# A change to a kernel

A Trainium2 kernel in raw Bass. Each change is traced through the code before it is run; then its result is given, and at the end why.

## The inputs

From the reference program:

~~~python
kernel_name = 'mk_metaformer_d2_conv_nchw128_r2_36a2cf'
~~~

The reference program's inputs, by name, type and shape:

~~~text
x: float32 [4, 64, 128, 128]
L0_conv_s_ll: float32 [64]
L0_conv_s_lh: float32 [64]
L0_conv_s_hl: float32 [64]
L0_conv_s_hh: float32 [64]
L0_conv_w1: float32 [64, 256]
L0_conv_b1: float32 [64]
L0_conv_w2: float32 [256, 64]
L0_conv_b2: float32 [256]
L0_ffn_gate_w: float32 [32, 64]
L0_ffn_gate_b: float32 [32]
L0_ffn_weight1: float32 [32, 65, 256]
L0_ffn_weight2: float32 [32, 257, 64]
L1_conv_w_ud: float32 [64, 64, 9]
L1_conv_w_du: float32 [64, 64, 9]
L1_conv_w_lr: float32 [64, 64, 9]
L1_conv_w_rl: float32 [64, 64, 9]
L1_ffn_router_w: float32 [64, 8]
L1_ffn_router_b: float32 [8]
L1_ffn_expert_w: float32 [8, 64, 64]
L1_ffn_expert_b: float32 [8, 64]
~~~

## The kernel

This version passes the check below. Parts that the changes do not touch are left out, as marked.

~~~python
import numpy as np
import concourse.bass as bass
from concourse import mybir
from contextlib import ExitStack
F32 = mybir.dt.float32
F32R = mybir.dt.float32r
BF16 = mybir.dt.bfloat16
U32 = mybir.dt.uint32
ACT = mybir.ActivationFunctionType
ALU = mybir.AluOpType
AXX = mybir.AxisListType.X
P = 128
B, C, H, W = 4, 64, 128, 128
HP, WP = H // 2, W // 2
JR = 4
N = JR * W
NG = HP // JR
CHUNKS = NG * B
SLOT = B * HP * WP
TOK = HP * W
E0, HID, K0 = 32, 256, 8
XBUFS = 10
E1 = 8
TAPS = 9
ND = 5
PAD = 8
# ... lines 27 to 32 left out
def wait(engine, sem, count):
    if not isinstance(count, int) or count > 0:
        engine.wait_ge(sem, count)
def settle(engine, sem):
    engine.sem_inc(sem, 1)
def pipelined(engine, step, total, unroll, lag, tail=0, head=1):
# ... lines 39 to 49 left out
class Chain:
    def __init__(self, engine, sem, base=0, count=0):
        self.engine, self.sem, self.base, self.count = engine, sem, base, count
    def __call__(self, instruction):
        self.count += 1
        instruction.then_inc(self.sem, 1)
        self.engine.wait_ge(self.sem, self.base + self.count)
def bcast(ap, axis, count):
    out = ap.unsqueeze(axis)
    shape = list(out.shape)
    shape[axis] = count
    return out.to_broadcast(shape)
class Mem:
    def __init__(self, nc, ctx, phase):
# ... lines 64 to 69 stand in the diff
        return self.ctx.enter_context(self.nc.semaphore(f"{self.phase}_{name}"))
    def sems(self, name, n):
        return [self.sem(f"{name}{i}") for i in range(n)]
MIX_LOADS = 2 + 12 + 1 + 2
def load_mixture(sp, g, a):
    def load(dst, src):
        sp.dma_start(dst, src, allow_slow_non_contiguous=True).then_inc(g.mix_loaded, 16)
# ... lines 77 to 82 left out
class Views:
    def __init__(self, tensor, at):
        self.tensor, self.at = tensor, at
    def take(self, *shape, parts=P):
        n = int(np.prod(shape))
        v = self.tensor[0:parts, self.at:self.at + n]
        self.at += n
        assert self.at <= self.tensor.shape[1]
        if len(shape) == 1:
            return v
        names = "abcde"[:len(shape)]
        sizes = {c: s for c, s in zip(names, shape)}
        return v.rearrange(f"p ({' '.join(names)}) -> p {' '.join(names)}", **sizes)
def setup_block0(nc, g, a):
    with ExitStack() as ctx:
# ... lines 98 to 110 left out
        loaded, ident_ready, const_ready = m.sem("loaded"), m.sem("ident"), m.sem("const")
        turned, gate_blocks, gate_centred = m.sem("turned"), m.sem("gblk"), m.sem("gcen")
        rec_ready, rec_turned, exp_ready, chain, done = (
            m.sem("rec"), m.sem("recT"), m.sem("es"), m.sem("chain"), m.sem("done"))
        g.setup_sems = [loaded, ident_ready, const_ready, turned, gate_blocks, gate_centred, rec_ready, rec_turned,
                        exp_ready, chain, done]
        NL = 2 * 8 + 1 + 4 + 1
        with nc.Block() as block:
            @block.sync
            def _(sp):
                def load(dst, src):
                    sp.dma_start(dst, src, allow_slow_non_contiguous=True).then_inc(loaded, 16)
                for h in range(2):
                    part = slice(h * C, h * C + C)
                    load(w1n[:, :, h], a["w1"].rearrange("o (j c) -> o j c", j=4))
                    load(gwn[:, h], a["gate_w"])
                    load(w2n[part, :, 0:C], a["w2"].rearrange("(j c) o -> c j o", j=4))
                    load(w2n[part, :, C:C + 1], a["b2"].rearrange("(j c o) -> c j o", j=4, o=1))
                    for j, s in enumerate(("s_ll", "s_lh", "s_hl", "s_hh")):
                        load(s4[part, j:j + 1], a[s].rearrange("(c o) -> c o", o=1))
                load(g.b1[0:C], a["b1"].rearrange("(c o) -> c o", o=1))
                for q in range(4):
                    load(g.gate_b[q * E0:q * E0 + E0, :], a["gate_b"].rearrange("(e o) -> e o", o=1))
                load(g.w2bias, a["weight2"][:, HID:HID + 1, :].rearrange("e h o -> e (h o)"))
                sp.wait_ge(loaded, 16 * NL)
            @block.gpsimd
            def _(pool):
                pool.memset(g.ident, 0.0).then_inc(ident_ready, 1)
                pool.wait_ge(ident_ready, 1)
                pool.affine_select(out=g.ident, in_=g.ident, compare_op=ALU.not_equal, fill=1.0,
                                   base=0, pattern=[[-1, P]], channel_multiplier=1).then_inc(ident_ready, 1)
            @block.vector
            def _(dve):
# ... lines 144 to 170 left out
                dve.tensor_tensor(g.Cm[:], g.ident, g.J[:], ALU.subtract).then_inc(const_ready, 1)
                dve.wait_ge(loaded, 16 * NL)
# ... lines 173 to 178 left out
                dve.wait_ge(turned, 1)
# ... lines 180 to 200 left out
            def _(act):
                act.wait_ge(loaded, 16 * NL)
                act.activation(es[:], s4[:], ACT.Exp).then_inc(exp_ready, 1)
            @block.tensor
            def _(pe):
                pe.wait_ge(ident_ready, 2)
                pe.wait_ge(loaded, 16 * NL)
                for j in range(4):
                    pe.transpose(psT[:, j * C:j * C + C], w1n[:, j].rearrange("o h c -> o (h c)"), g.ident[0:C, 0:C])
                pe.transpose(psG[:, 0:E0], gwn[:].rearrange("e h c -> e (h c)"), g.ident[0:E0, 0:E0]).then_inc(turned, 1)
                pe.wait_ge(rec_ready, 1)
                for v in range(2):
                    last = pe.transpose(psB[:, v * P:v * P + P], bcomb[:, v].rearrange("p r c -> p (r c)"), g.ident)
                last.then_inc(rec_turned, 1)
                pe.wait_ge(const_ready, 1)
                pe.wait_ge(gate_blocks, 1)
                pe.matmul(psG[:, 256:256 + 2 * E0], g.Cm[:], gtb[:], start=True, stop=True,
                          ).then_inc(gate_centred, 1)
def wavelet_mixer(nc, g, a):
    AHEAD = 3
    LAG = 5
    PAIRS = CHUNKS // 2
    with ExitStack() as ctx:
        m = Mem(nc, ctx, "wm")
        xc = [m.ps("xc0"), m.ps("xc1")]
# ... lines 226 to 243 left out
        with nc.Block() as block:
# ... lines 245 to 285 left out
            def _(pe):
# ... lines 287 to 318 left out
                def token_centre(c):
                    wait(pe, s["x1"], c + 1)
                    wait(pe, s["tsquared"], c)
                    pe.matmul(tc[:], g.Cm[:], buf(c), start=True, stop=True).then_inc(s["tcentred"], 1)
# ... lines 323 to 350 left out
            def _(act):
                load_ln_exp(nc, act)
                def square(c):
                    wait(act, s["centred"], c + 1)
                    wait(act, s["parts"], c - 1)
                    act.activation(sq[c % 2], xc[c % 2][:], ACT.Square).then_inc(s["squared"], 1)
                def log_of_variance(c):
                    wait(act, s["var"], c + 1)
                    wait(act, s["normed"], c - 1)
# ... lines 360 to 363 left out
                def copy_low(c):
                    wait(act, s["low"], c + 1)
                    wait(act, s["rec"], c - 1)
                    act.activation(lowS[c % 2], tv[:, 0:N // 2], ACT.Identity, bias=g.b1[:]).then_inc(s["low_s"], 1)
# ... lines 368 to 391 left out
            def _(pool):
                def low_of_square(c):
                    wait(pool, s["high"], c + 1)
                    pool.tensor_tensor(sq_lo[:], sq[c % 2], sq_hi[:].bitcast(F32), ALU.subtract).then_inc(s["parts"], 1)
                def low_of_x(c):
                    wait(pool, s["xhigh"], c + 1)
                    wait(pool, s["centred"], c - 1)
                    pool.tensor_tensor(xl[c % 2][:], buf(c), xh[c % 2][:].bitcast(F32), ALU.subtract
                                       ).then_inc(s["xparts"], 1)
                for c in range(2):
                    low_of_x(c)
                for c in steps:
                    if now(c):
                        low_of_square(c)
                    if now(c + 2):
                        low_of_x(c + 2)
            @block.vector
            def _(dve):
                dve.tensor_copy(Cmr[:], g.Cm[:]).then_inc(exact_ready, 1)
# ... lines 411 to 425 left out
                def normalise(c):
                    wait(dve, s["rstd"], c + 1)
                    wait(dve, s["low"], c - 1)
                    dve.tensor_tensor(nn[c % 2], xc[c % 2][:], rr[c % 2], ALU.mult).then_inc(s["normed"], 1)
# ... lines 430 to 433 left out
                def scale_logits(pair):
# ... lines 435 to 437 left out
                    at = p * (TOK + PAD) + k * N
                    dve.tensor_tensor(g.E[:, at:at + N], lg[:], trs, ALU.mult).then_inc(s["glog"], 1)
                def block_top(pair):
                    k, p = divmod(pair, B // 2)
                    at = p * (TOK + PAD) + k * N
# ... lines 443 to 446 left out
                for c in range(CHUNKS + LAG + 1):
# ... lines 448 to 455 left out
                    if c >= 7 and c % 2 == 1:
                        block_top((c - 7) // 2)
                    if now(c - 1):
# ... lines 459 to 464 stand in the diff
        v.take(P), v.take(2 * E0), v.take(E0, B), v.take(1), v.take(K0), v.take(2))
    g.small_at = v.at
def expert_choice(nc, g, a):
    GROUPS = 4
    ROUNDS = E0 // GROUPS
    SHARE = 6 * N
    with ExitStack() as ctx:
        m = Mem(nc, ctx, "ec")
        swapm, sel64, sele, hpc, thr, base = g.swapm, g.sel64, g.sele, g.hpc, g.thr, g.base
        ex = Views(g.X, 0).take(2 * TOK + PAD)
        v = Views(g.X, g.small_at)
        gath, xcg = v.take(2, K0, C), v.take(2, K0, C)
        sqg = gath
        mx, own, oth = v.take(2, 8), v.take(2, 17), v.take(2, 17)
        mg, nb, zt, rz = v.take(2), v.take(2), v.take(2), v.take(2)
# ... lines 480 to 483 left out
        jf = v.take(2, K0)
        mean, var, pooled = v.take(2, K0), v.take(2, K0), v.take(2, C)
        hT = v.take(2, E0 * B)
        hid = g.W1[:, 0:ROUNDS, :]
        idx = m.sb("idx", [P, 2, K0], U32)
        jdx = m.sb("jdx", [P, 2, K0], U32)
# ... lines 490 to 495 stand in the diff
            m.sem(n) for n in ("chain", "swr", "sw", "nb", "exp", "pk", "sw2", "rows", "gath"))
        indexed, vln, vexp, pooled_r, poolT, pT_r, hid_r, hT_r, out_r, oT_r, outT_r, done = (
            m.sem(n) for n in ("mi", "vln", "vexp", "pool", "poolT", "pT", "hid", "hT", "out", "oT", "outT", "dn"))
        hid_s, hid_t, removed, padded_r, shared, mixed = g.setup_sems[2:8]
        pair_of = [g.E[:, 0:TOK], g.E[:, TOK + PAD:2 * TOK + PAD]]
        rest_of = [g.E[:, 0:TOK + PAD], g.E[:, TOK:2 * TOK + PAD]]
        data_of = [ex[:, 0:TOK], ex[:, TOK + PAD:2 * TOK + PAD]]
        padded = [ex[:, 0:TOK + PAD], ex[:, TOK:2 * TOK + PAD]]
# ... lines 504 to 509 stand in the diff
            def _(dve):
                link = Chain(dve, chain)
                dve.memset(pT[C:C + 1], 1.0).then_inc(padded_r, 1)
                for p in range(2):
                    last = dve.max(out=mx[:, p], in_=g.cand[:, p])
# ... lines 515 to 520 left out
                dve.tensor_scalar(nb, nb, g.gate_b[:], None, ALU.add).then_inc(biased, 1)
                for p in range(2):
# ... lines 523 to 526 left out
                    dve.tensor_scalar(rows[:, p], own[:, p, K0:2 * K0], 2.0, base[:, p:p + 1],
                                      ALU.mult, ALU.add).then_inc(rows_ready, 1)
# ... lines 529 to 531 left out
                dve.tensor_scalar(own[:, :, K0:2 * K0], jf, hpc, None, ALU.add).then_inc(packed, 1)
# ... lines 533 to 535 left out
                shape = [P, 2, K0, K0]
# ... lines 537 to 554 left out
                dve.wait_ge(gathered, 16 * 2 * K0)
# ... lines 556 to 570 left out
                dve.tensor_tensor(pair_of[0][:, SHARE:TOK], data_of[0][:, SHARE:TOK], pair_of[0][:, SHARE:TOK],
                                  ALU.subtract).then_inc(done, 1)
                dve.tensor_tensor(pair_of[1], data_of[1], pair_of[1], ALU.subtract).then_inc(done, 1)
                dve.wait_ge(done, 2)
            @block.scalar
            def _(act):
                load_ln_exp(nc, act)
                act.wait_ge(biased, 1)
                for p in range(2):
                    act.activation(own[:, p, 0:K0], mx[:, p], ACT.Exp, bias=nb[:, p:p + 1]).then_inc(exped, 1)
# ... lines 581 to 586 stand in the diff
                act.activation(var, var, ACT.Exp, scale=-0.5).then_inc(vexp, 1)
                act.activation(warm[:], g.eps[:, 0:1], ACT.Gelu)
                act.wait_ge(padded_r, 3)
                act.wait_ge(poolT, 1)
                act.activation(pT[0:C, :, 0:B], psp[0:C, 0:P].rearrange("p (b e) -> p e b", b=B), ACT.Copy
                               ).then_inc(pT_r, 1)
                for r in range(0, ROUNDS, 2):
                    act.wait_ge(hid_r, r + 2)
                    act.activation(hid[:, r:r + 2], psh[:, r * HID:(r + 2) * HID].rearrange("p (r n) -> p r n", r=2),
                                   ACT.Copy).then_inc(hid_s, 1)
                turned = psh[:].rearrange("p (r t j x) -> p t r j x", r=ROUNDS, t=2, j=GROUPS)
# ... lines 598 to 603 left out
                src = psp[0:C, 256:256 + E0 * B].rearrange("p (e a b) -> p a b e", e=E0, a=2)
# ... lines 605 to 608 left out
                for b in range(B):
                    p, b2 = divmod(b, 2)
                    for h in range(2):
                        q = slice((2 * b2 + h) * E0, (2 * b2 + h + 1) * E0)
                        last = act.activation(g.D[q, p, h * C:h * C + C], pst[q, p * C:p * C + C], ACT.Copy,
                                              scale=rz[q, p:p + 1])
                last.then_inc(mixed, 1)
                act.wait_ge(mixed, 1)
            @block.gpsimd
            def _(pool):
# ... lines 619 to 624 stand in the diff
                        pool.indirect_dma_start(
                            out=gath[:, p, i, :], out_offset=None,
# ... lines 627 to 632 stand in the diff
                                   ALU.subtract).then_inc(shared, 1)
                pool.wait_ge(shared, 1)
            @block.tensor
# ... lines 636 to 641 stand in the diff
                pe.wait_ge(pooled_r, 1)
                for p in range(2):
                    last = pe.matmul(psp[0:C, p * 2 * E0:(p + 1) * 2 * E0], pooled[:, p], sel64,
# ... lines 645 to 654 left out
                for r in range(ROUNDS):
                    pe.wait_ge(hid_s, r // 2 + 1)
                    for t in range(2):
                        at = r * HID + t * P
# ... lines 659 to 674 left out
def apply_and_first_scan(nc, g, a):
    BEHIND = 11
    LINES = 128
    PAIRS = CHUNKS // 2
    STEPS = (LINES + BEHIND + 3) // 4
    SWITCH = CHUNKS // 2
    with ExitStack() as ctx:
        m = Mem(nc, ctx, "af")
# ... lines 683 to 689 stand in the diff
        s.update(zip(("hi", "full", "lo", "conv"), g.scan_sems[0][:4]))
        s.update(zip(("high", "parts"), g.setup_sems[0:2]))
        Xv = g.X[:].rearrange("p (s n) -> p s n", s=2)
        Xl = g.X[:].rearrange("p (s b j w) -> p s b j w", s=2, b=B, j=HP)
# ... lines 694 to 699 stand in the diff
            return (sq_late if n >= SWITCH else sq_early)[n % 2]
        def buf(n):
            return (late if n >= SWITCH else early)[n % B]
# ... lines 703 to 707 left out
        with nc.Block() as block:
            @block.sync
            def _(sp):
                def load(n):
# ... lines 712 to 719 stand in the diff
                    if n + 2 < CHUNKS:
# ... lines 721 to 726 stand in the diff
            def _(pe):
                def convolve(n):
                    out = ps[n % 2][:, 0:B * 64].rearrange("p (b w) -> p b w", b=B)
                    pe.wait_ge(s["hi"], n)
                    for t in (g.Tlo[0], g.Thi[0]):
# ... lines 732 to 734 left out
                    pe.wait_ge(s["lo"], n)
# ... lines 736 to 739 left out
                def delta(n):
                    k, p = divmod(n // 2, 2)
                    at = p * (TOK + PAD) + k * N
# ... lines 743 to 747 left out
                    last.then_inc(s["delta"], 2)
                def centre(n):
                    wait(pe, s["x2"], n + 1)
                    wait(pe, s["normed"], n - 1)
                    src = buf(n).rearrange("p (q v) -> p v q", v=2)
                    for h, v in ((0, 0), (1, 1), (0, 1), (1, 0)):
                        rows = slice(h * C, h * C + C)
# ... lines 755 to 757 left out
                def variance(n):
                    wait(pe, s["parts"], n + 1)
                    wait(pe, s["high"], n + 1)
                    wait(pe, s["lnv"], n)
                    wait(pe, s["x2"], min(n // 2 * 2 + (4 if n % 2 else 2), CHUNKS))
                    pe.matmul(vv[:], Jr[:], sq_hi[n % 2][:], start=True, stop=False)
                    pe.matmul(vv[:], Jr[:], sq_lo[:], start=False, stop=True).then_inc(s["var"], 1)
                for t in range(STEPS):
                    for i in range(4):
# ... lines 767 to 769 left out
                        if i == 0 and t < PAIRS:
                            delta(2 * t)
                        if i == 1 and t < PAIRS:
                            centre(2 * t)
                        if i == 2 and 1 <= t <= PAIRS:
                            variance(2 * t - 1)
# ... lines 776 to 781 stand in the diff
                def square(n):
                    wait(act, s["centred"], n + 1)
                    wait(act, s["normed"], n - 1)
                    act.activation(halves(sq(n)), xc[n % 2], ACT.Square).then_inc(s["squared"], 1)
                    wait(act, s["var"], n - 1)
                    act.activation(halves(sq_hi[n % 2][:]), xc[n % 2], ACT.Square).then_inc(s["high"], 1)
                def rstd(n):
                    wait(act, s["var"], n + 1)
                    act.activation(sq(n), vv[:], ACT.Ln, bias=g.eps[:, 0:1]).then_inc(s["lnv"], 1)
                    act.wait_ge(s["lnv"], n + 1)
                    act.activation(sq(n), sq(n), ACT.Exp, scale=-0.5).then_inc(s["rstd"], 1)
                for t in range(PAIRS + 1):
                    if t < PAIRS:
                        square(2 * t)
                    if t >= 1:
                        rstd(2 * t - 1)
                    if t < PAIRS:
                        rstd(2 * t)
# ... lines 800 to 805 stand in the diff
                    wait(pool, s["var"], n)
                    pool.tensor_tensor(sq_lo[:], sq(n), sq_hi[n % 2][:].bitcast(F32), ALU.subtract
                                       ).then_inc(s["parts"], 1)
            @block.vector
            def _(dve):
                def split(x, n):
                    wait(dve, s["full"], n)
                    dve.wait_ge(s["hi"], n + 1)
                    dve.tensor_tensor(g.yl[:, :, inner], x, g.yh[:, :, inner].bitcast(F32), ALU.subtract
                                      ).then_inc(s["lo"], 1)
                def scan_line(n):
                    x = Xl[:, n % 2, :, n // 2:n // 2 + 1, :].rearrange("p b j w -> p b (j w)")
                    if n == 0:
                        wait(dve, s["normed"], B)
                        dve.tensor_copy(g.yh[:, :, inner], x).then_inc(s["hi"], 1)
# ... lines 821 to 824 left out
                    if n % (2 * JR) == 0:
                        wait(dve, s["normed"], (n // (2 * JR) + 1) * B)
                    dve.scalar_tensor_tensor(g.yh[:, :, inner], conv, 0.0, x, ALU.max, ALU.add
                                             ).then_inc(s["hi"], 1)
                    dve.scalar_tensor_tensor(x, conv, 0.0, x, ALU.max, ALU.add).then_inc(s["full"], 1)
                    split(x, n)
                def add_delta(n):
                    dve.wait_ge(s["delta"], n + 1)
                    dve.wait_ge(xin[n % B], n // B * 16 + 16)
                    dve.tensor_tensor(buf(n), dl[n % 2][:], buf(n), ALU.add).then_inc(s["x2"], 1)
                def norm(n):
                    k, b = divmod(n, B)
                    at = b * HP * WP + k * (JR * WP)
# ... lines 838 to 923 stand in the diff
        m = Mem(nc, ctx, f"s{i}")
        ps = [m.ps(f"ps{r}") for r in range(2)]
        hi_ready, full_ready, lo_ready, conv_done, turned, staged = g.scan_sems[i % 2]
        Xv = g.X[:].rearrange("p (s b j w) -> p s b j w", s=2, b=B, j=HP)
# ... lines 928 to 932 left out
                return Xv[:, slot, :, bass.ds(j, 1), :].rearrange("p b j w -> p b (j w)")
            return Xv[:, slot, :, :, bass.ds(j, 1)].rearrange("p b j w -> p b (j w)")
        def place(n):
# ... lines 936 to 945 stand in the diff
                        load_mixture(sp, g, a)
            @block.tensor
            def _(pe):
                def step(k, r):
                    n = 2 * k + r
                    out = ps[r][:, 0:B * 64].rearrange("p (b w) -> p b w", b=B)
                    pe.wait_ge(hi_ready, n)
                    for t in (g.Tlo[i], g.Thi[i]):
                        for d in range(ND):
                            pe.matmul(out, t[:, d * P:d * P + P], g.yh[:, :, d:d + 64],
                                      start=(t is g.Tlo[i] and d == 0), stop=False)
                    pe.wait_ge(lo_ready, n)
                    for d in range(ND):
                        last = pe.matmul(out, g.Thi[i][:, d * P:d * P + P], g.yl[:, :, d:d + 64],
# ... lines 960 to 966 stand in the diff
            def _(dve):
                def split(x, n):
                    wait(dve, full_ready, n + (1 if turn else 0))
                    dve.wait_ge(hi_ready, n + 1)
                    dve.tensor_tensor(g.yl[:, :, inner], x, g.yh[:, :, inner].bitcast(F32), ALU.subtract
                                      ).then_inc(lo_ready, 1)
                def step(n):
                    j, slot = place(n)
                    x = line(j, slot) if vertical else xs[n % RING][:]
                    dve.wait_ge(conv_done, n)
                    if not vertical:
                        dve.wait_ge(staged, n)
                    conv = ps[n % 2][:, 0:B * 64].rearrange("p (b w) -> p b w", b=B)
                    dve.scalar_tensor_tensor(g.yh[:, :, inner], conv, 0.0, x, ALU.max, ALU.add
                                             ).then_inc(hi_ready, 1)
                    full = x
                    if turn:
                        full = g.ybuf[slot][:]
                        wait(dve, turned, n // 2)
                    dve.scalar_tensor_tensor(full, conv, 0.0, x, ALU.max, ALU.add
                                             ).then_inc(full_ready, 1)
                    split(full, n)
                j, slot = place(0)
                x = line(j, slot)
                dve.tensor_copy(g.yh[:, :, inner], x).then_inc(hi_ready, 1)
# ... lines 992 to 999 stand in the diff
                    def pair_of_rows(k):
                        act.wait_ge(full_ready, 2 * k + 2)
                        for h in range(2):
                            for v in range(2):
                                dst = Xv[h * C:h * C + C, v, :, bass.ds(63 - k, 1), :]
                                last = act.activation(dst.rearrange("p b j w -> p b (j w)"),
                                                      g.ybuf[h][v * C:v * C + C], ACT.Copy)
                        last.then_inc(turned, 1)
                    pair_of_rows(0)
                    with act.Fori(1, 64) as k:
                        pair_of_rows(k)
            else:
                @block.scalar
                def _(act):
                    stored = turned
                    def fetch(n):
                        wait(act, stored, n - RING)
                        act.activation(xs[n % RING][:], line(*place(n)), ACT.Copy).then_inc(staged, 1)
                    def store(n):
                        act.wait_ge(full_ready, n)
                        act.wait_ge(lo_ready, n + 1)
                        act.activation(line(*place(n)), xs[n % RING][:], ACT.Copy).then_inc(stored, 1)
                    for n in range(1, RING - 1):
                        fetch(n)
                    for n in range(1, LINES):
                        if n + RING - 2 < LINES:
                            fetch(n + RING - 2)
                        store(n)
def top2_mixture(nc, g, a, y_out):
# ... lines 1029 to 1031 left out
    TILES = N // P
# ... lines 1033 to 1036 left out
    PAIRS = CHUNKS // 2
# ... lines 1038 to 1040 left out
    with ExitStack() as ctx:
# ... lines 1042 to 1056 left out
        R = [m.sb(f"R{u}", [P, GR]) for u in range(2)]
# ... lines 1058 to 1063 left out
        po = [m.ps(f"po{i}") for i in range(2)]
        pg = [m.ps(f"pg{i}", (P, 2 * N)) for i in range(2)]
        x2_in, nd_in = ([[m.sem(f"{n}{u}{i}") for i in range(2)] for u in range(2)] for n in ("x2i", "nd"))
        y_st = m.sems("yst", 2)
        s = {n: m.sem(n) for n in (
# ... lines 1069 to 1071 left out
        chain, pool_chain, act_chain, chain0, prep_done = (
            m.sem(n) for n in ("chain", "pchain", "achain", "chain0", "prepd"))
# ... lines 1074 to 1076 left out
        def xview(t, i):
            k, u = divmod(t, 2)
            at = (2 * u + i) * HP * WP + k * (JR * WP)
# ... lines 1080 to 1088 left out
        with nc.Block() as block:
            @block.sync
            def _(sp):
# ... lines 1092 to 1126 left out
                for i in range(2):
                    sp.wait_ge(y_st[i], 16 * 2 * PAIRS)
            @block.tensor
            def _(pe):
# ... lines 1131 to 1137 left out
                def tiles(t, i):
                    n = 2 * t + i
                    wait(pe, s["xcs"], n + 1)
                    for bank, t0, done, free in order:
# ... lines 1142 to 1144 left out
                        for v in range(2):
                            at = (t0 + v) * P
# ... lines 1147 to 1158 left out
                def broadcast(t, q):
# ... lines 1160 to 1163 left out
                    for h in range(2):
                        at = h * E1 + 2 * ep
# ... lines 1166 to 1200 left out
            def _(act):
# ... lines 1202 to 1214 left out
                def read_tiles(t, i):
# ... lines 1216 to 1219 left out
                    for bank, t0, done, free in order:
                        wait(act, s[done], n + 1)
                        rows = (i * TILES + t0) * 2
# ... lines 1223 to 1266 left out
            def _(pool):
# ... lines 1268 to 1289 left out
                def split(t):
# ... lines 1291 to 1293 left out
                    wait(pool, s["turned"], 2 * t - 2)
# ... lines 1295 to 1302 left out
                    pool.tensor_tensor(gp[u][:, :, 2], gp[u][:, :, 1].bitcast(F32), none, ALU.add).then_inc(s["gates"], 1)
# ... lines 1304 to 1321 left out
            def _(dve):
# ... lines 1323 to 1360 left out
                def choose(t, n):
                    revb = rev[:].unsqueeze(1).to_broadcast(wide)
                    def linked(instruction, count):
                        instruction.then_inc(chain, 1)
                    def before(count):
                        dve.wait_ge(chain, t * LINKS + count)
# ... lines 1367 to 1369 left out
                    elif n == 1:
                        before(1)
                        dve.tensor_tensor(L[:], L[:], over(m1[:]), ALU.subtract).then_inc(s["shifted"], 1)
# ... lines 1373 to 1425 left out
def metaformer_kernel(nc, a, out):
    g = Shared()
    with ExitStack() as ctx:
# ... lines 1429 to 1431 left out
        g.x2s = nc.dram_tensor("x2s", [CHUNKS, P, N], F32).ap()
        g.Cm, g.Jr = m.sb("Cm", [P, P]), m.sb("J", [P, P], F32R)
        g.J = g.Jr[:].bitcast(F32)
        g.eps = m.sb("eps", [P, 2])
# ... lines 1436 to 1442 stand in the diff
        g.xr = [v.take(N) for _ in range(XBUFS)]
        g.sq, g.rr, g.nn, g.tsq = ([v.take(N) for _ in range(2)] for _ in range(4))
        g.lowS = [v.take(N // 2) for _ in range(2)]
        g.ts = [v.take(N) for _ in range(4)]
        g.trs = v.take(N)
        v = Views(g.X, 2 * (TOK + PAD))
        g.W1, g.W2 = v.take(E0, HID), v.take(E0, 2, C)
        g.ident, g.Alow, g.Brec, g.Gc = v.take(P), v.take(2, C), v.take(2, P), v.take(2 * E0)
        g.w2bias = v.take(C, parts=E0)
        g.small_at = v.at
# ... lines 1453 to 1478 stand in the diff
           "b2": "L0_conv_b2", "gate_w": "L0_ffn_gate_w", "gate_b": "L0_ffn_gate_b",
           "weight1": "L0_ffn_weight1", "weight2": "L0_ffn_weight2", "w_ud": "L1_conv_w_ud",
           "w_du": "L1_conv_w_du", "w_lr": "L1_conv_w_lr", "w_rl": "L1_conv_w_rl",
# ... lines 1482 to 1496 left out
~~~

## The check

Each version is built for the chip and then run in the instruction-level simulator with its race detector on. The run must end, and the outputs must be finite and agree with the reference within bounds. A version can fail by a data race, a semaphore race, a deadlock, NaN or inf, wrong values, a read of memory that it has not written, or a refusal by the build. The simulator fills memory that was never written with NaN and refuses most reads of bytes that still belong to an earlier tile.

## Change 1, to the kernel above

~~~diff
--- before.py
+++ after.py
@@ -64,6 +64,8 @@
         self.nc, self.ctx, self.phase = nc, ctx, phase
     def sb(self, name, shape, dt=F32):
         return self.ctx.enter_context(self.nc.sbuf_tensor(f"{self.phase}_{name}", shape, dt))
+    def right(self, name, shape, dt=F32):
+        return self.ctx.enter_context(self.nc.sbuf_tensor(f"{self.phase}_{name}", shape, dt, side="right"))
     def ps(self, name, shape=(P, 512), dt=F32):
         return self.ctx.enter_context(self.nc.psum_tensor(f"{self.phase}_{name}", list(shape), dt))
     def sem(self, name):
@@ -459,6 +461,36 @@
                         normalise(c - 1)
                     if now(c - 3):
                         copy_tokens(c - 3)
+W_NAMES = ("w_ud", "w_du", "w_lr", "w_rl")
+def tap_blocks(t, pi):
+    Tv = t.rearrange("p (d po c) -> p d po c", d=ND, po=2)
+    rows = slice(pi * C, pi * C + C)
+    if pi == 0:
+        return [(Tv[rows, 0:5, 0, :], 0, 5), (Tv[rows, 1:5, 1, :], 1, 4)]
+    return [(Tv[rows, 0:4, 0, :], 1, 4), (Tv[rows, 0:5, 1, :], 0, 5)]
+def tap_pieces(g, i, taps_of):
+    for pi in range(2):
+        his, los = tap_blocks(g.Thi[i][:], pi), tap_blocks(g.Tlo[i][:], pi)
+        for (hi, t0, taps), (lo, _, _) in zip(his, los):
+            yield hi, lo, taps_of[pi * C:pi * C + C, t0:t0 + 2 * taps - 1:2, :]
+def load_taps(sp, g, a, i, wn):
+    for h in range(2):
+        sp.dma_start(wn[:, h], a[W_NAMES[i]].rearrange("o c t -> o (c t)")).then_inc(g.taps_loaded, 16)
+def turn_taps(pe, g, i, wn, ident, out):
+    pe.wait_ge(g.taps_loaded, 32 * (i + 1))
+    wv = wn.rearrange("o h (c t) -> o t (h c)", t=TAPS)
+    for t in range(TAPS):
+        last = pe.transpose(out[:, t * C:t * C + C], wv[:, t], ident)
+    last.then_inc(g.taps_turned, 1)
+def taps_high(dve, g, i, piece):
+    hi, _, src = piece
+    dve.wait_ge(g.taps_cleared, i + 1)
+    dve.wait_ge(g.taps_turned, i + 1)
+    dve.tensor_copy(hi, src).then_inc(g.taps_hi, 1)
+def taps_low(dve, g, i, piece):
+    hi, lo, src = piece
+    dve.wait_ge(g.taps_hi, 4 * (i + 1))
+    dve.tensor_tensor(lo, src, hi.bitcast(F32), ALU.subtract).then_inc(g.taps_lo, 1)
 def choice_constants(g):
     v = Views(g.X, g.small_at)
     g.swapm, g.sel64, g.sele, g.hpc, g.thr, g.base = (
@@ -490,6 +522,7 @@
         rows = m.sb("rows", [P, 2, K0], U32)
         pT = m.sb("pT", [P, E0, 32])
         warm = m.sb("warm", [P, 1])
+        wn, wf = m.sb("wn", [C, 2, C * TAPS]), m.sb("wf", [P, TAPS, C])
         psw, psp, pst = (m.ps(n) for n in ("psw", "psp", "pst"))
         psh = m.ps("psh", (P, ROUNDS * HID))
         chain, swap_ready, swapped, biased, exped, packed, swapped2, rows_ready, gathered = (
@@ -504,6 +537,7 @@
         with nc.Block() as block:
             @block.sync
             def _(sp):
+                load_taps(sp, g, a, 0, wn)
                 for sem in g.scan_sems[1][4:6]:
                     sp.sem_clear(sem)
             @block.vector
@@ -581,6 +615,13 @@
                 for p in range(2):
                     act.activation(data_of[p], pair_of[p], ACT.Exp, bias=nb[:, p:p + 1],
                                    accum_out=own[:, p, 16:17]).then_inc(exped, 1)
+                act.wait_ge(g.taps_turned, 1)
+                act.activation(wf[:], psh[:, 0:TAPS * C].rearrange("p (t c) -> p t c", t=TAPS), ACT.Copy
+                               ).then_inc(g.taps_copied, 1)
+                act.wait_ge(g.taps_cleared, 1)
+                act.wait_ge(g.taps_copied, 1)
+                for hi, _, src in tap_pieces(g, 0, wf):
+                    act.activation(hi, src, ACT.Copy).then_inc(g.taps_hi, 1)
                 act.wait_ge(vln, 1)
                 act.activation(var, var, ACT.Ln, bias=g.eps[:, 1:2]).then_inc(vexp, 1)
                 act.wait_ge(vexp, 1)
@@ -619,6 +660,9 @@
                 pool.memset(ex[:, TOK:TOK + PAD], SENTINEL).then_inc(padded_r, 1)
                 pool.memset(pT[0:C], 0.0)
                 pool.memset(g.D[:], 0.0).then_inc(padded_r, 1)
+                for t in (g.yh, g.yl, g.Thi[0]):
+                    pool.memset(t[:].bitcast(F32), 0.0)
+                pool.memset(g.Tlo[0][:].bitcast(F32), 0.0).then_inc(g.taps_cleared, 1)
                 for p in range(2):
                     pool.wait_ge(rows_ready, p + 1)
                     for i in range(K0):
@@ -627,6 +671,11 @@
                             in_=g.x1tok.rearrange("b j w (h c) -> (b j w h) c", h=2),
                             in_offset=bass.IndirectOffsetOnAxis(ap=rows[:, p, i:i + 1], axis=0),
                         ).then_inc(gathered, 16)
+                pool.wait_ge(g.taps_cleared, 1)
+                pool.wait_ge(g.taps_hi, 4)
+                for hi, lo, src in tap_pieces(g, 0, wf):
+                    pool.tensor_tensor(lo, src, hi.bitcast(F32), ALU.subtract).then_inc(g.taps_lo, 1)
+                pool.wait_ge(g.taps_lo, 4)
                 pool.wait_ge(pooled_r, 1)
                 pool.wait_ge(removed, 1)
                 pool.tensor_tensor(pair_of[0][:, 0:SHARE], data_of[0][:, 0:SHARE], pair_of[0][:, 0:SHARE],
@@ -636,6 +685,7 @@
             def _(pe):
                 pe.wait_ge(swap_ready, 1)
                 pe.matmul(psw[:, 0:2], swapm, mg, start=True, stop=True).then_inc(swapped, 1)
+                turn_taps(pe, g, 0, wn[:], g.ident[0:C, 0:C], psh)
                 pe.wait_ge(packed, 1)
                 pe.matmul(psw[:, 64:98], swapm, own.rearrange("p a b -> p (a b)"), start=True, stop=True
                           ).then_inc(swapped2, 1)
@@ -683,7 +733,8 @@
         sq_hi, sq_lo, Jr = [m.sb(f"sqh{i}", [P, N], F32R) for i in range(2)], m.sb("sql", [P, N], F32R), g.Jr
         dl = [m.ps(f"dl{i}") for i in range(2)]
         vv = dl[1]
-        xc = [m.ps(f"xc{u}", (P, 2 * N))[:].rearrange("p (h n) -> p h n", h=2)[:, :, 0:N // 2] for u in range(2)]
+        banks = [m.ps(f"xc{u}", (P, 2 * N)) for u in range(2)]
+        xc = [t[:].rearrange("p (h n) -> p h n", h=2)[:, :, 0:N // 2] for t in banks]
         ps = [m.ps(f"ps{r}") for r in range(2)]
         xin, x2_out = m.sems("xin", B), m.sems("x2o", B)
         s = {n: m.sem(n) for n in ("delta", "x2", "centred", "squared", "var", "lnv", "rstd", "normed")}
@@ -694,6 +745,9 @@
         early = [Xv[:, 1, (b + 1) * HP * WP - N:(b + 1) * HP * WP] for b in range(B)]
         late = [g.E[:, b * N:b * N + N] for b in range(B)]
         inner = slice(2, 2 + 64)
+        spare = Views(g.E, 6 * N)
+        wn, unit = spare.take(2, C * TAPS, parts=C), spare.take(C, parts=C)
+        FREE = 4 * PAIRS - BEHIND
         sq_early = [Xv[:, 0, (b + 1) * HP * WP - N:(b + 1) * HP * WP] for b in range(2)]
         sq_late = [g.E[:, (B + b) * N:(B + b) * N + N] for b in range(2)]
         def sq(n):
@@ -712,8 +766,6 @@
                     wait(sp, x2_out[n % B], n // B * 16)
                     wait(sp, s["centred"], n - B + 1)
                     sp.dma_start(buf(n), g.x1s[n:n + 1].rearrange("t p n -> p (t n)")).then_inc(xin[n % B], 16)
-                for sem in g.weight_sems:
-                    sp.sem_clear(sem)
                 for n in range(2):
                     load(n)
                 for n in range(CHUNKS):
@@ -721,6 +773,8 @@
                         load(n + 2)
                     wait(sp, s["x2"], n + 1)
                     sp.dma_start(g.x2s[n:n + 1].rearrange("t p n -> p (t n)"), buf(n)).then_inc(x2_out[n % B], 16)
+                    if n == CHUNKS - B:
+                        load_taps(sp, g, a, 1, wn)
                 for b in range(B):
                     sp.wait_ge(x2_out[b], 16 * NG)
             @block.tensor
@@ -776,6 +830,10 @@
                         if i == 3 and t < PAIRS:
                             variance(2 * t)
                             centre(2 * t + 1)
+                        if n == FREE:
+                            pe.wait_ge(s["normed"], CHUNKS - 1)
+                            pe.wait_ge(g.unit_ready, 1)
+                            turn_taps(pe, g, 1, wn, unit, banks[0])
             @block.scalar
             def _(act):
                 load_ln_exp(nc, act)
@@ -800,6 +858,8 @@
                         square(2 * t + 1)
             @block.gpsimd
             def _(pool):
+                pool.memset(g.Thi[1][:].bitcast(F32), 0.0)
+                pool.memset(g.Tlo[1][:].bitcast(F32), 0.0).then_inc(g.taps_cleared, 1)
                 for n in range(CHUNKS):
                     pool.wait_ge(s["high"], n + 1)
                     pool.wait_ge(s["squared"], n + 1)
@@ -838,86 +898,25 @@
                     dve.wait_ge(s["rstd"], n + 1)
                     dve.tensor_tensor(Xv[:, :, at:at + JR * WP], xc[n % 2], halves(sq(n)), ALU.mult
                                       ).then_inc(s["normed"], 1)
+                pieces = list(tap_pieces(g, 1, banks[0][:, 0:TAPS * C].rearrange("p (t c) -> p t c", t=TAPS)))
                 for t in range(STEPS):
                     for i in range(4):
                         n = line(t, i)
                         if n is not None:
                             scan_line(n)
+                            if n == FREE - 4:
+                                dve.wait_ge(s["delta"], CHUNKS - 2)
+                                dve.tensor_tensor(unit, g.Cm[0:C, 0:C], g.J[0:C, 0:C], ALU.add).then_inc(g.unit_ready, 1)
+                            if FREE + 2 <= n < FREE + 6:
+                                taps_high(dve, g, 1, pieces[n - FREE - 2])
+                            if FREE + 6 <= n < FREE + 10:
+                                taps_low(dve, g, 1, pieces[n - FREE - 6])
                         if i < 2 and t < PAIRS:
                             add_delta(2 * t + i)
                         if i == 2 and 1 <= t <= PAIRS:
                             norm(2 * t - 1)
                         if i == 3 and t < PAIRS:
                             norm(2 * t)
-def scan_weights(nc, g, a, passes, in_x):
-    with ExitStack() as ctx:
-        m = Mem(nc, ctx, f"sw{passes[0]}")
-        v = Views(g.X, 0)
-        wn = {i: v.take(2, C * TAPS, parts=C) if in_x else m.sb(f"wn{i}", [C, 2, C * TAPS]) for i in passes}
-        wf = [v.take(TAPS, C) if in_x else m.sb(f"wf{i}", [P, TAPS, C]) for i in range(2)]
-        ident = v.take(P) if in_x else m.sb("id", [P, P])
-        loads = 16 * 2 * len(passes)
-        psa, psb = ([m.ps(f"{n}{i}") for i in range(2)] for n in ("a", "b"))
-        loaded, idr, turned, copied, chain, done, pads = g.weight_sems
-        A8 = 8
-        def blocks(t, pi):
-            Tv = t.rearrange("p (d po c) -> p d po c", d=ND, po=2)
-            rows = slice(pi * C, pi * C + C)
-            if pi == 0:
-                return [(Tv[rows, 0:5, 0, :], 0, 5), (Tv[rows, 1:5, 1, :], 1, 4)]
-            return [(Tv[rows, 0:4, 0, :], 1, 4), (Tv[rows, 0:5, 1, :], 0, 5)]
-        with nc.Block() as block:
-            @block.sync
-            def _(sp):
-                for i in passes:
-                    w = ("w_ud", "w_du", "w_lr", "w_rl")[i]
-                    for h in range(2):
-                        sp.dma_start(wn[i][:, h], a[w].rearrange("o c t -> o (c t)")).then_inc(loaded, 16)
-                sp.wait_ge(loaded, loads)
-            @block.tensor
-            def _(pe):
-                pe.wait_ge(loaded, loads)
-                pe.wait_ge(idr, 1)
-                for n, i in enumerate(passes):
-                    wait(pe, copied, n - 1)
-                    wv = wn[i][:].rearrange("o h (c t) -> o t (h c)", t=TAPS)
-                    for t in range(TAPS):
-                        dst = psa[n % 2][:, t * C:t * C + C] if t < A8 else psb[n % 2][:, 0:C]
-                        last = pe.transpose(dst, wv[:, t], ident[0:C, 0:C])
-                    last.then_inc(turned, 1)
-            @block.scalar
-            def _(act):
-                for n in range(len(passes)):
-                    act.wait_ge(turned, n + 1)
-                    wait(act, done, n - 1)
-                    act.activation(wf[n % 2][:, 0:A8], psa[n % 2][:].rearrange("p (t c) -> p t c", t=A8), ACT.Copy)
-                    act.activation(wf[n % 2][:, A8], psb[n % 2][:, 0:C], ACT.Copy).then_inc(copied, 1)
-            @block.vector
-            def _(dve):
-                link = Chain(dve, chain)
-                dve.tensor_tensor(ident[:], g.Cm[:], g.J[:], ALU.add).then_inc(idr, 1)
-                if not in_x:
-                    dve.memset(g.rt[:], 0.0).then_inc(pads, 1)
-                for t in (g.yh, g.yl):
-                    dve.memset(t[:].bitcast(F32), 0.0).then_inc(pads, 1)
-                for n, i in enumerate(passes):
-                    for t in (g.Thi[i], g.Tlo[i]):
-                        Tv = t[:].rearrange("p (d po c) -> p d po c", d=ND, po=2)
-                        dve.memset(Tv[0:C, 0, 1, :].bitcast(F32), 0.0)
-                        dve.memset(Tv[C:P, ND - 1, 0, :].bitcast(F32), 0.0)
-                    dve.wait_ge(copied, n + 1)
-                    for pi in range(2):
-                        for dst, t0, taps in blocks(g.Thi[i][:], pi):
-                            last = dve.tensor_copy(dst, wf[n % 2][pi * C:pi * C + C, t0:t0 + 2 * taps - 1:2, :])
-                    link(last)
-                    for pi in range(2):
-                        his = blocks(g.Thi[i][:], pi)
-                        for (dst, t0, taps), (hi, _, _) in zip(blocks(g.Tlo[i][:], pi), his):
-                            last = dve.tensor_tensor(dst, wf[n % 2][pi * C:pi * C + C, t0:t0 + 2 * taps - 1:2, :],
-                                                     hi.bitcast(F32), ALU.subtract)
-                    last.then_inc(done, 1)
-                dve.wait_ge(pads, 2 if in_x else 3)
-                dve.wait_ge(done, len(passes))
 def scan_pass(nc, g, a, i):
     vertical, reverse, turn = i < 2, i % 2 == 1, i == 1
     with ExitStack() as ctx:
@@ -936,10 +935,16 @@
             k, r = divmod(n, 2)
             return (63 - k, 1 - r) if reverse else (k, r)
         inner = slice(2, 2 + 64)
+        NEXT = (2, 3) if i == 1 else ()
+        wn = {q: m.sb(f"wn{q}", [C, 2, C * TAPS]) for q in NEXT}
+        turned_taps = {q: m.ps(f"tp{q}", (P, 2 * N)) for q in NEXT}
+        unit = m.sb("unit", [C, C])
         with nc.Block() as block:
             if i in (1, 2):
                 @block.sync
                 def _(sp):
+                    for q in NEXT:
+                        load_taps(sp, g, a, q, wn[q][:])
                     for sem in g.scan_sems[1 - i % 2]:
                         sp.sem_clear(sem)
                     if i == 2:
@@ -960,7 +965,15 @@
                                          start=False, stop=(d == ND - 1))
                     last.then_inc(conv_done, 1)
                 step(0, 1)
-                with pe.Fori(1, 64) as k:
+                first = 1
+                for q in NEXT:
+                    with pe.Fori(first, first + 4) as k:
+                        for r in range(2):
+                            step(k, r)
+                    first += 4
+                    pe.wait_ge(g.unit_ready, 2)
+                    turn_taps(pe, g, q, wn[q][:], unit[:], turned_taps[q])
+                with pe.Fori(first, 64) as k:
                     for r in range(2):
                         step(k, r)
             @block.vector
@@ -992,8 +1005,25 @@
                 if turn:
                     dve.tensor_copy(g.ybuf[slot][:], x).then_inc(full_ready, 1)
                 split(x, 0)
+                if i == 1:
+                    dve.memset(g.rt[:], 0.0)
+                    dve.tensor_tensor(unit[:], g.Cm[0:C, 0:C], g.J[0:C, 0:C], ALU.add).then_inc(g.unit_ready, 1)
+                pieces = {q: list(tap_pieces(g, q, turned_taps[q][:, 0:TAPS * C].rearrange("p (t c) -> p t c", t=TAPS)))
+                          for q in NEXT}
                 for n in range(1, LINES):
                     step(n)
+                    for q in NEXT:
+                        at = n - (12 if q == 2 else 22)
+                        if 0 <= at < 4:
+                            taps_high(dve, g, q, pieces[q][at])
+                        if 4 <= at < 8:
+                            taps_low(dve, g, q, pieces[q][at - 4])
+            if NEXT:
+                @block.gpsimd
+                def _(pool):
+                    for q in NEXT:
+                        pool.memset(g.Thi[q][:].bitcast(F32), 0.0)
+                        pool.memset(g.Tlo[q][:].bitcast(F32), 0.0).then_inc(g.taps_cleared, 1)
             if turn:
                 @block.scalar
                 def _(act):
@@ -1436,7 +1466,8 @@
         g.b1, g.b2c, g.gate_b = m.sb("b1", [P, 1]), m.sb("b2c", [P, 2]), m.sb("gate_b", [P, 1])
         g.experts_loaded, g.settled = m.sem("experts_loaded"), m.sem("settled")
         g.mix_loaded = m.sem("mix_loaded")
-        g.weight_sems = [m.sem(f"w_{n}") for n in ("ld", "id", "tn", "cp", "ch", "dn", "pads")]
+        g.taps_loaded, g.unit_ready, g.taps_turned, g.taps_copied, g.taps_hi, g.taps_lo, g.taps_cleared = (
+            m.sem(f"w_{n}") for n in ("ld", "id", "tn", "cp", "hi", "lo", "clr"))
         g.scan_sems = [[m.sem(f"{n}{r}") for n in ("hi", "full", "lo", "conv", "turned", "staged")] for r in range(2)]
         g.X = m.sb("X", [P, 2 * SLOT])
         v = Views(g.X, 0)
@@ -1453,26 +1484,33 @@
         with ExitStack() as early:
             me = Mem(nc, early, "g")
             g.E = me.sb("E", [P, 2 * TOK + PAD])
-            g.cand = me.sb("cand", [P, B // 2, NG * K0])
-            choice_constants(g)
-            setup_block0(nc, g, a)
-            wavelet_mixer(nc, g, a)
-            g.D = me.sb("D", [P, B // 2, P])
-            expert_choice(nc, g, a)
-            g.Thi, g.Tlo = ({0: me.sb(n, [P, ND * P], F32R)} for n in ("Th", "Tl"))
-            g.yh, g.yl = me.sb("yh0", [P, B, 68], F32R), me.sb("yl0", [P, B, 68], F32R)
-            scan_weights(nc, g, a, (0,), True)
+            g.Thi, g.Tlo = {}, {}
+            with ExitStack() as choice:
+                mc = Mem(nc, choice, "g")
+                g.cand = mc.right("cand", [P, B // 2, NG * K0])
+                choice_constants(g)
+                setup_block0(nc, g, a)
+                wavelet_mixer(nc, g, a)
+                g.D = me.sb("D", [P, B // 2, P])
+                g.Thi[0], g.Tlo[0] = me.sb("Thi0", [P, ND * P], F32R), me.sb("Tlo0", [P, ND * P], F32R)
+                g.yh, g.yl = me.sb("yh0", [P, B, 68], F32R), me.sb("yl0", [P, B, 68], F32R)
+                expert_choice(nc, g, a)
+            second = ctx.enter_context(ExitStack())
+            ms = Mem(nc, second, "g")
+            g.Thi[1], g.Tlo[1] = ms.right("Thi1", [P, ND * P], F32R), ms.right("Tlo1", [P, ND * P], F32R)
             apply_and_first_scan(nc, g, a)
         g.wexp, g.bn = m.sb("wexp", [P, E1 // 2, C]), m.sb("bn", [12 * E1, C])
         g.rbias, g.rt = m.sb("rbias", [P, E1]), m.sb("rt", [P, 2 * E1])
         with ExitStack() as mid:
             mm = Mem(nc, mid, "g")
-            g.Thi, g.Tlo = ({i: mm.sb(f"{n}{i}", [P, ND * P], F32R) for i in (1, 2, 3)} for n in ("Thi", "Tlo"))
+            for i in (2, 3):
+                g.Thi[i], g.Tlo[i] = mm.sb(f"Thi{i}", [P, ND * P], F32R), mm.sb(f"Tlo{i}", [P, ND * P], F32R)
             g.yh, g.yl = mm.sb("yh", [P, B, 68], F32R), mm.sb("yl", [P, B, 68], F32R)
             g.ybuf = [mm.sb(f"yb{r}", [P, B, 64]) for r in range(2)]
-            scan_weights(nc, g, a, (1, 2, 3), False)
             for i in (1, 2, 3):
                 scan_pass(nc, g, a, i)
+                if i == 1:
+                    second.close()
         top2_mixture(nc, g, a, out)
 _INPUTS = {"x": "x", "s_ll": "L0_conv_s_ll", "s_lh": "L0_conv_s_lh", "s_hl": "L0_conv_s_hl",
            "s_hh": "L0_conv_s_hh", "w1": "L0_conv_w1", "b1": "L0_conv_b1", "w2": "L0_conv_w2",
~~~

### Trace

1. The hunks, in order.
- `Mem.right`: an SBUF tensor with `side="right"`.
- New helpers `tap_blocks`, `tap_pieces`, `load_taps`, `turn_taps`, `taps_high`, `taps_low`, on `taps_loaded/turned/hi/lo/cleared`.
- `expert_choice`: `wn`, `wf`; SP loads weight 0; ACT copies `psh` to `wf` and writes `Thi[0]`; Pool clears `yh`, `yl`, `Thi[0]`, `Tlo[0]` and writes `Tlo[0]`; PE turns taps into `psh`.
- `apply_and_first_scan`: `banks`; `spare` views of `g.E`; weight 1 loaded late, turned into `banks[0]`, split on DVE; Pool clears `Thi[1]`, `Tlo[1]`.
- `scan_weights` deleted.
- `scan_pass`: for `i == 1`, weights 2 and 3 loaded, turned into `tp2`, `tp3`, and split; PE loop cut; `g.rt` cleared.
- Kernel: new semaphores, `g.cand` and `Thi[1]`/`Tlo[1]` on the right, `Thi[2..3]` and new `yh`, `yl` in `mid`, `second.close()` after pass 1.

2. Weight 0 in `expert_choice`. `turn_taps` waits `32 * (0 + 1)` = 32; only two DMAs of 16 exist by then, so 32 is the full total. The nine transposes fill `psh` columns 0 to 575; each 64-column output stays in one bank, t=8 starting at 512. ACT waits `taps_turned` 1, copies, and waits `taps_copied` 1 before any read of `wf`. Its later `pT_r` increment therefore follows the read of `psh`. Lines 645 to 654 are left out, so the exact wait before `psh` is reused is not visible.

3. Can this phase deadlock? Pool's clears come before the `rows_ready` waits, so ACT's `taps_cleared` 1 depends on nothing from ACT. Pool's `taps_hi` 4 comes from four ACT writes (two blocks for each `pi`). PE waits only on the DMA after its `psw` matmul. No cycle appears. Pool touches `wf`, `Thi[0]` and `Tlo[0]`, all in SBUF, which is legal since it only lacks PSUM.

4. Space. X is 131072 bytes and E 65568. In the passing apply phase `cand` 1024, `D` 1024, taps 5120, `yh`/`yl` 2176, `Cm`/`J` 1024 and squares 6144 bring the visible sum to 213152. That is already above 224 KiB less 16 KiB (212992), so that figure is not the limit in this build. In the new `expert_choice` the sum is 196640 + 1024 + 1024 + 5120 + 2176 + 1024 + 11204 (`idx`, `jdx`, `rows`, `pT`, `warm`, `wn`, `wf`) = 218212. The new apply phase has 196640 + 1024 + 5120 + 2176 + 1024 + 6144 + 5120 = 217248. Both are below 229376. The exact limit is not printed, so no refusal can be shown.

5. Weight 1 in the apply phase. CHUNKS = 64, PAIRS = 32, FREE = 117. `wn` takes E floats 3072 to 4223 and `unit` 4224 to 4287: the slices k = 6 to 8 for p = 0, last read by `delta` near n = 33. SP loads at n = 60 after `x2` ≥ 61, and `add_delta(60)` waited `delta` ≥ 61. Those reads are over. `unit` is written after `delta` ≥ 62. `late` and `sq_late` end at float 3071, so nothing overlaps.

6. `banks[0]` underlies `xc[0]`, used by even n. PE waits `normed` ≥ 63, which includes `norm(62)`, its last reader; chunk 63 uses `banks[1]`. `variance(62)` and `rstd(62)` need no later PE work, so the wait can be met. The load wait is 64; the first 32 increments were consumed in the previous phase and two DMAs give the rest. DVE's four high pieces at lines 119 to 122 and low pieces at 123 to 126 fit below 128. This closes.

7. Pass 1, weights 2 and 3. SP runs `for q in NEXT: load_taps(sp, g, a, q, wn[q][:])`, so four DMAs leave back to back, all with `.then_inc(g.taps_loaded, 16)`. The count starts at 64 and ends at 128. Before reading `wn[2]`, PE executes `pe.wait_ge(g.taps_loaded, 32 * (i + 1))` with i = 2, that is 96. Does 96 mean that both halves of `wn[2]` landed?

8. It does not. Nothing separates the q = 2 loads from the q = 3 loads. The Trainium skill's DMA page states that engines finish independently, that completion is not FIFO per issuing engine, and that two in-flight DMAs on one semaphore can pass a wait with the later one's increments. Take 24 increments from q = 2 and 8 from q = 3: the value is 64 + 32 = 96 while part of `wn[2]` is still in flight. The transposes may then read it. Different increments can meet this wait. The final wait for q = 3 is 128, the total, and is sound.

9. Does something else delay PE? Before this wait PE runs `Fori(1, 5)` and waits `unit_ready` 2, both fed by DVE and neither tied to the DMA. Time alone is not an order.

10. Remaining pass 1 counts. `taps_cleared` goes to 3 and 4 on Pool in sequence; `taps_high` waits 3 and 4. `taps_turned` 3 is due after n = 9 and needed at n = 12; 4 is due after n = 17 and needed at n = 22. PSUM is 2 + 2 × 2 = 6 banks. `second.close()` follows pass 1, the last user of `Thi[1]`. No deadlock.

11. The deleted block also held `for t in (g.yh, g.yl): dve.memset(t[:].bitcast(F32), 0.0)`, run for the `mid` tensors. Who clears them now? The Pool clears in `expert_choice` reach `yh0` and `yl0` only; `mid` makes new `mm.sb("yh", ...)` and `yl`. In pass 1 DVE writes only `[:, :, inner]`, columns 2 to 65, while PE reads `g.yh[:, :, d:d + 64]` for d = 0 to 4, reaching columns 0, 1, 66 and 67. No printed line writes them; lines 928 to 932 are left out and sit among the view definitions.

12. What do those columns hold? `mid` yh starts after 1024 + 256 + 32 + 64 + 10240 = 11616 bytes, if allocation restarts where E began: inside old `sq_late[1]` and `wn`. Those bytes were written, with finite values, so the edges of every line would be wrong. Whether the simulator refuses old bytes under a raw allocation cannot be told from the code; otherwise this is seen when outputs are compared.

13. Ranking. Two faults stand: unwritten borders of the new `yh`/`yl`, certain to spoil values, and the wait for 96 that q = 3's increments can help meet. The border fault is read first, but if the simulator does not refuse the old bytes (step 12), it shows only at the end of the run. The semaphore fault is structural, and a race detector can report it during pass 1. The forecast is a semaphore race on `taps_loaded`, with wrong values behind it.

Verdict before the run: it fails with a semaphore race (chance of passing: 4 in 100).

### Result

The version failed with a data race.

~~~text
RaceCondition: Serialization hazard (Pool instruction with Q7 core 4 reading SBUF partitions 64-79 then Pool instruction with Q7 core 0 reading SBUF partitions 64-79): the earlier instruction completes at semaphore $187 >= 256 and engine Pool has only waited for $187 >= 0 when the current instruction issues; two Q7 cores both reading, or both writing, the same 16 SBUF partitions at the same time can corrupt data and hang the Pool engine (seen on trn2 hardware). Make the Pool engine wait for the earlier instruction's completion before it issues the current one.
Earlier instruction:
I-5334 :  PL DMACopy out=[dt.float32@g_X_set+30619:[[32768, 128], [1, 64]]] in=[dt.float32@x1tok_set:[[64, 65536], [1, 64]], dt.uint32@ec_rows_set+15:[[16, 128], [1, 1]], R[Pool_last_index_5332]] queue=qPoolDynamic mode=Copy oob_is_err=True cce_op=AluOpType.bypass single_packet=False ant_dge_precooked=False  update:S[ec_gath]+=16
Current instruction:
I-5339 :  PL TensorTensor out=[dt.float32r@g_Tlo0_set+40960:[[640, 64], [128, 4], [1, 64]]] in=[dt.float32@ec_wf_set+36928:[[576, 64], [128, 4], [1, 64]], dt.float32@g_Thi0_set+40960:[[640, 64], [128, 4], [1, 64]]] op=AluOpType.subtract  update:S[g_w_lo]++1
~~~

## Trying a fix

The message pairs two Pool instructions. The earlier, `I-5334`, is the last gather (`ec_rows_set+15`, so p = 1, i = 7); sixteen gathers of 16 bring `gathered`, `$187`, to 256. The current one, `I-5339`, writes `g_Tlo0_set+40960`, partition 64. Its cores are counted from that start, so core 0 takes partitions 64-79, while the gather reads `rows` there with core 4. Pool has waited 0 on `gathered`. The new `tap_pieces` subtractions stand ahead of the `pooled_r` wait, whose DVE producer follows all gathers. Pool itself must wait for 256 before those subtractions; the gathers stay asynchronous until then. The trace leaves two faults that would follow: increments for q = 3 can satisfy the wait for 96 (steps 7 and 8), and the new `yh`/`yl` borders are never cleared (step 11).

~~~diff
--- before.py
+++ after.py
@@ -674,4 +674,5 @@
                 pool.wait_ge(g.taps_cleared, 1)
                 pool.wait_ge(g.taps_hi, 4)
+                pool.wait_ge(gathered, 16 * 2 * K0)
                 for hi, lo, src in tap_pieces(g, 0, wf):
                     pool.tensor_tensor(lo, src, hi.bitcast(F32), ALU.subtract).then_inc(g.taps_lo, 1)
@@ -946,4 +947,5 @@
                     for q in NEXT:
                         load_taps(sp, g, a, q, wn[q][:])
+                        sp.wait_ge(g.taps_loaded, 32 * (q + 1))
                     for sem in g.scan_sems[1 - i % 2]:
                         sp.sem_clear(sem)
@@ -1002,4 +1004,8 @@
                 j, slot = place(0)
                 x = line(j, slot)
+                if i == 1:
+                    for t in (g.yh, g.yl):
+                        dve.memset(t[:, :, 0:2].bitcast(F32), 0.0)
+                        dve.memset(t[:, :, 66:68].bitcast(F32), 0.0)
                 dve.tensor_copy(g.yh[:, :, inner], x).then_inc(hi_ready, 1)
                 if turn:
~~~

Pool waits for the full 256, which needs no later Pool work, so no deadlock appears. SP issues the q = 3 loads only after 96, so their increments follow the counted ones. The border memsets touch columns disjoint from `inner` and precede the DVE copy that releases PE through `hi_ready`. No space is added. The remaining risk is a further hazard in the left-out lines, or a first-time check of the late weight turns in the later phases. Chance of passing: 70 in 100.

The patched version passed the check.

The pass confirms that waiting for `gathered` 256 cures the Pool hazard; the patched version was not run on a chip. The SP wait and the border memsets were run only together with it, so neither is proven alone. The patch gives up overlap of the `tap_pieces` subtractions with outstanding gathers, and of the q = 2 and q = 3 loads; a PE wait for 128 would keep the latter. "whose DVE producer follows all gathers" rests on left-out lines and is likely.

## Why change 1 failed

The deciding rule comes from the message: two Q7 cores must not read the same 16 partitions at once, and Pool must wait for the earlier completion. A `pi == 0` piece starts at partition 0, as the gathers do, so its cores match.

Before the change, Pool's first compute after the gathers followed `pool.wait_ge(pooled_r, 1)`, which is likely ordered behind DVE's `dve.wait_ge(gathered, 16 * 2 * K0)`. Its operands also start at partition 0, so its cores match those of the gathers in any case. The hazard is real on trn2.

The trace in hindsight. Step 3 went wrong. It tested Pool only for deadlock and for PSUM access, and took "legal" as enough. It never set `pool.tensor_tensor(lo, src, hi.bitcast(F32), ALU.subtract)` beside its neighbour on the same queue, `pool.indirect_dma_start(`, nor asked what Pool had waited for on `gathered`. The Trainium skill's GPSIMD page warns that consecutive Pool instructions do not order the cores, though it describes a read of another core's writes; the read against read case is the message's.

Step 13 ranked only pass 1 faults, so its forecast of a semaphore race on `taps_loaded` was wrong: the run stopped with a data race in `expert_choice`, which runs earlier. The recounted sums in step 4 hold. The wait for 96 in steps 7 and 8 and the uncleared borders in step 11 are sound suspicions from the code. The failing run did not reach them, and the patched version mends both, so no run showed either fault by itself.

To carry over. When an instruction is added to the Pool queue, compare the start partitions of its operands with those of the Pool instructions that may still be in flight, gathers included.
